# A change to a kernel

A Trainium2 kernel in raw Bass. Each change is traced through the code before it is run; then its result is given, and at the end why.

## The inputs

From the reference program:

~~~python
kernel_name = 'mk_perceiver_d1_seqx_r4_1b18ce'
~~~

The reference program's inputs, by name, type and shape:

~~~text
x: float32 [16, 64, 256]
ctx_1024: float32 [16, 1601, 256]
L0_xattn_Wq: float32 [256, 256]
L0_xattn_bq: float32 [256]
L0_xattn_Wk: float32 [256, 256]
L0_xattn_bk: float32 [256]
L0_xattn_Wv: float32 [256, 256]
L0_xattn_bv: float32 [256]
L0_xattn_Wo: float32 [256, 256]
L0_xattn_bo: float32 [256]
L0_attn_W_in: float32 [1160, 256]
L0_attn_W_conv: float32 [512, 1, 4]
L0_attn_b_conv: float32 [512]
L0_attn_A_log: float32 [8, 64, 64]
L0_attn_D: float32 [8, 64]
L0_attn_dt_bias: float32 [8]
L0_attn_norm_w: float32 [512]
L0_attn_W_out: float32 [256, 512]
L0_ffn_Ws1: float32 [256, 1024]
L0_ffn_bs1: float32 [1024]
L0_ffn_Ws2: float32 [512, 256]
L0_ffn_bs2: float32 [256]
L0_ffn_We1: float32 [12, 256, 1536]
L0_ffn_be1: float32 [12, 1536]
L0_ffn_We2: float32 [12, 768, 256]
L0_ffn_be2: float32 [12, 256]
L0_ffn_Wr: float32 [256, 12]
L0_ffn_br: float32 [12]
~~~

## The kernel

This version passes the check below. Parts that the changes do not touch are left out, as marked.

~~~python
from contextlib import ExitStack
import numpy as np
import concourse.bass as bass
from concourse import mybir
F32 = mybir.dt.float32
F32R = mybir.dt.float32r
BF16 = mybir.dt.bfloat16
U32 = mybir.dt.uint32
ALU = mybir.AluOpType
ACT = mybir.ActivationFunctionType
AX_X = mybir.AxisListType.X
P = 128
NB, L, D = 16, 64, 256
TOK = NB * L
TT = TOK // P
KD = D // P
LN_EPS = 1e-5
S = 1601
H, DH = 16, 16
ROWS = [P] * (S // P) + [S % P]
NT = len(ROWS)
HC = P // DH
# ... lines 23 to 31 stand in the diff
RMS_EPS = 1e-6
FAR = 2.0 ** 100
A_MIN = 1e-25
E, HR, HS = 12, 768, 512
TAU = 1.5
class Chain:
    def __init__(self, eng, sem):
        self.eng, self.sem, self.n = eng, sem, 0
    def did(self, ins):
        self.n += 1
        ins.then_inc(self.sem, 1)
        return self.n
    def wait(self):
        self.eng.wait_ge(self.sem, self.n)
    def link(self, ins):
        self.did(ins)
        self.wait()
def load_inputs(nc, d, sb):
    with ExitStack() as ctx:
# ... lines 51 to 59 left out
        def _(pool):
# ... lines 61 to 66 left out
            c.link(pool.affine_select(out=sb["hmask"][:, :], in_=sb["hmask"][:, :], compare_op=ALU.is_ge,
                                      fill=0.0, base=0, pattern=[[-DH, HC]], channel_multiplier=1))
            c.link(pool.affine_select(out=sb["hmask"][:, :], in_=sb["hmask"][:, :], compare_op=ALU.is_ge,
                                      fill=0.0, base=DH - 1, pattern=[[DH, HC]], channel_multiplier=-1))
        @block.vector
        def _(dve):
            dve.wait_ge(made, 6)
            for i in range(HQ):
                for c in range(KD):
                    ins = nc.vector.tensor_reduce(sb["qmask"][:, c * HQ + i:c * HQ + i + 1], sb["hmask"][:, i::HQ],
                                                  AX_X, ALU.add)
            ins.then_inc(chain, 1)
def layer_norm(nc, sb, tag):
    with ExitStack() as ctx:
# ... lines 81 to 84 left out
        xln = ctx.enter_context(nc.sbuf_tensor(f"{tag}_xln", [P, TT, D], F32))
# ... lines 86 to 94 left out
        def _(dve):
# ... lines 96 to 102 left out
            nc.vector.tensor_scalar(vare[:, :], mv[:, :, 1], LN_EPS, None, ALU.add).then_inc(var_ready, 1)
            dve.wait_ge(rstd_ready, 1)
            for t in range(TT):
                nc.vector.tensor_scalar(xln[:, t, :], sb["x"][:, t, :], mv[:, t, 0:1], rstd[:, t:t + 1],
                                        ALU.subtract, ALU.mult).then_inc(xln_ready, 1)
# ... lines 108 to 127 left out
def query_projection(nc, d, sb, a):
    with ExitStack() as ctx:
        wq = ctx.enter_context(nc.sbuf_tensor("wq", [P, KD, D], F32))
        bq = ctx.enter_context(nc.sbuf_tensor("bq", [P, KD], F32))
        q = ctx.enter_context(nc.sbuf_tensor("q", [P, KD, TOK], F32))
# ... lines 133 to 161 left out
        def _(act):
            act.wait_ge(loaded, 32)
            nc.scalar.mul(bqs[:, :], bq[:, :], DH ** -0.5).then_inc(scaled, 1)
            act.wait_ge(scaled, 1)
            for j in range(2 * KD):
                m, n = j // 2, j % 2
                act.wait_ge(done, j + 1)
                nc.scalar.activation(q[:, m, n * 512:(n + 1) * 512], ps[:, j, :], ACT.Identity,
                                     bias=bqs[:, m:m + 1], scale=DH ** -0.5).then_inc(scaled, 1)
# ... lines 171 to 175 left out
            for j in range(2 * KD):
                m, n = j // 2, j % 2
                dve.wait_ge(high, j + 1)
                part = a["qTh"][:, m, n * 512:(n + 1) * 512].bitcast(F32)
                nc.vector.tensor_tensor(a["qTl"][:, m, n * 512:(n + 1) * 512], q[:, m, n * 512:(n + 1) * 512],
                                        part, ALU.subtract)
def attention(nc, d, sb, a):
    with ExitStack() as ctx:
        def sbuf(name, shape, dt=F32):
            return ctx.enter_context(nc.sbuf_tensor(name, shape, dt))
        def sem(name):
            return ctx.enter_context(nc.semaphore(name))
        ctxT = [sbuf(f"ctxT{b}", [P, KD, S]) for b in range(2)]
        kT = [[sbuf(f"kT{b}{part}", [P, KD, S], F32R) for part in "hl"] for b in range(2)]
        qbd = [[sbuf(f"qbd{b}{part}", [P, KD, HC, L], F32R) for part in "hl"] for b in range(2)]
        prob = sbuf("prob", [P, SLOTS, H, L])
        mx = sbuf("mx", [P, SLOTS, H])
        vb = sbuf("vb", [P, SLOTS, D])
# ... lines 194 to 200 stand in the diff
        ps_k = ctx.enter_context(nc.psum_tensor("ps_k", [P, 512], F32))
        ps_o = ctx.enter_context(nc.psum_tensor("ps_o", [P, 512], F32))
        ctx_loaded = [sem("ctx_loaded0"), sem("ctx_loaded1")]
        qbd_ready = sem("qbd_ready")
        k_product = sem("k_product")
        kh_ready = sem("kh_ready")
        kT_ready = sem("kT_ready")
        v_product = sem("v_product")
        vb_ready = sem("vb_ready")
        scores_ready = sem("scores_ready")
        max_ready = sem("max_ready")
        sub_ready = sem("sub_ready")
        exp_ready = sem("exp_ready")
        half_ready = sem("half_ready")
        z_ready = sem("z_ready")
        rz_ready = sem("rz_ready")
        vn_ready = sem("vn_ready")
        pv_done = sem("pv_done")
# ... lines 219 to 222 left out
        def pairs(eng, batch, tail=None):
            for par in range(2):
                batch(par, par)
            with eng.Fori(1, NB // 2 - 1) as it:
                for par in range(2):
                    batch(it * 2 + par, par)
            for par in range(2):
                batch(NB - 2 + par, par)
            if tail:
                tail()
        def is_first(n):
            return isinstance(n, int) and n == 0
        def is_last(n):
            return isinstance(n, int) and n == NB - 1
        def before(t, par, back):
            i = (NT * par + t - back) % (2 * NT)
            return ROWS[i % NT], SLOT[i], i % 2
        @block.sync
        def _(sp):
            def batch(n, par):
                if not (isinstance(n, int) and n < 2):
                    sp.wait_ge(v_product, (n - 1) * NT)
                sp.dma_start(ctxT[par][:, :, :], d["ctxT"][n].rearrange("(c p) s -> p c s", p=P))\
                  .then_inc(ctx_loaded[par], 16)
            pairs(sp, batch)
        @block.gpsimd
        def _(pool):
            def spread_part(n, par, j):
                c, part = j // 2, j % 2
                src = (a["qTh"], a["qTl"])[part]
                pool.tensor_tensor(
# ... lines 254 to 266 stand in the diff
            def batch(n, par):
                if is_first(n):
                    for j in range(2 * KD):
                        spread_part(0, 0, j)
                for t in range(NT):
                    g = n * NT + t
                    rows, slot, i = before(t, par, 0)
                    pool.wait_ge(exp_ready, g + 1)
                    if not (isinstance(g, int) and g < 2):
# ... lines 276 to 286 stand in the diff
                m, (s0, w) = j % KD, KCH[j // KD]
                act.wait_ge(k_product, n * NK + j + 1)
                nc.scalar.activation(kT[par][0][:, m, s0:s0 + w], ps_k[:, 0:w], ACT.Identity,
                                     bias=a["bk"][:, m:m + 1]).then_inc(kh_ready, 1)
            def batch(n, par):
                if is_first(n):
                    for j in range(NK):
                        keys(0, 0, j)
                for t in range(NT):
                    g = n * NT + t
                    rows, slot, _ = before(t, par, 0)
                    if t < NK and not is_last(n):
                        keys(n + 1, 1 - par, t)
                    act.wait_ge(sub_ready, g + 1)
                    nc.scalar.activation(prob[0:rows, slot, :, :], prob[0:rows, slot, :, :], ACT.Exp)\
                        .then_inc(exp_ready, 1)
            pairs(act, batch)
        @block.tensor
        def _(pe):
            def keys(n, par, j):
                m, (s0, w) = j % KD, KCH[j // KD]
                if j == 0:
                    pe.wait_ge(ctx_loaded[par], (n - par) * 8 + 16)
                if not (is_first(n) and j == 0):
                    pe.wait_ge(kT_ready, n * NK + j)
                for k in range(KD):
                    ins = nc.tensor.matmul(ps_k[:, 0:w], a["wk"][:, k, m * P:(m + 1) * P],
                                           ctxT[par][:, k, s0:s0 + w], start=(k == 0), stop=(k == KD - 1))
                ins.then_inc(k_product, 1)
            def values_product(g, n, par, t, back):
                rows, slot, i = before(t, par, back)
                tile = (NT * par + t - back) % NT
                pe.wait_ge(vn_ready, g + 1)
                if tile == 0 and not is_first(n):
                    pe.wait_ge(o_read, n)
# ... lines 322 to 328 stand in the diff
                ins.then_inc(pv_done, 1)
            def batch(n, par):
                if is_first(n):
                    for j in range(NK):
                        keys(0, 0, j)
                for t in range(NT):
                    g = n * NT + t
                    rows, slot, i = before(t, par, 0)
                    s0 = t * P
                    if not (isinstance(g, int) and g < 2):
                        pe.wait_ge(vb_ready, g - 1)
                    for k in range(KD):
                        ins = nc.tensor.matmul(ps_v[i][0:rows, 0:D], ctxT[par][:, k, s0:s0 + rows],
                                               a["wv"][:, k, :], start=(k == 0), stop=(k == KD - 1))
                    ins.then_inc(v_product, 1)
                    if t == 0:
                        pe.wait_ge(kT_ready, n * NK + NK)
                        pe.wait_ge(qbd_ready, (n + 1) * 2 * KD)
                    if not (isinstance(g, int) and g < 2):
                        pe.wait_ge(sub_ready, g - 1)
                    for c in range(KD):
                        for kp, qp in ((0, 0), (0, 1), (1, 0)):
                            ins = nc.tensor.matmul(ps_s[i][0:rows, c, :], kT[par][kp][:, c, s0:s0 + rows],
# ... lines 352 to 375 stand in the diff
                nc.vector.reciprocal(rz[0:rows, i, :], z[0:rows, i, :]).then_inc(rz_ready, 1)
            def take_output(n):
                o = ps_o[:, :].rearrange("p (c i l) -> p (c i) l", c=KD, i=HQ)
                dve.wait_ge(pv_done, n * NT + NT)
                if not is_first(n):
                    dve.wait_ge(o_read, n)
                nc.vector.tensor_tensor(
                    otmp[:, :, :, :].rearrange("p c i l -> p (c i) l"), o,
                    sb["qmask"][:, :].unsqueeze(2).broadcast_to([P, KD * HQ, L]), ALU.mult).then_inc(o_half, 1)
                dve.wait_ge(o_half, n + 1)
                nc.vector.tensor_reduce(a["oT"][:, :, bass.ds(n * L, L)],
                                        otmp[:, :, :, :].rearrange("p c i l -> p c l i"), AX_X, ALU.add)\
                    .then_inc(o_read, 1)
            def low_keys(n, par, j):
                m, (s0, w) = j % KD, KCH[j // KD]
                dve.wait_ge(kh_ready, n * NK + j + 1)
                nc.vector.scalar_tensor_tensor(out=kT[par][1][:, m, s0:s0 + w], in0=ps_k[:, 0:w],
                                               scalar=a["bk"][:, m:m + 1],
                                               in1=kT[par][0][:, m, s0:s0 + w].bitcast(F32),
                                               op0=ALU.add, op1=ALU.subtract).then_inc(kT_ready, 1)
            def batch(n, par):
                if is_first(n):
                    for j in range(NK):
                        low_keys(0, 0, j)
# ... lines 400 to 431 stand in the diff
    with ExitStack() as ctx:
        ps = ctx.enter_context(nc.psum_tensor("op_ps", [P, TT, 512], F32))
        biased = ctx.enter_context(nc.semaphore("op_biased"))
        done = ctx.enter_context(nc.semaphore("op_done"))
        block = ctx.enter_context(nc.Block())
        @block.tensor
        def _(pe):
            for t in range(TT):
                for c in range(KD):
                    ins = nc.tensor.matmul(ps[:, t, 0:D], a["oT"][:, c, t * P:(t + 1) * P], a["wo"][:, c, :],
                                           start=(c == 0), stop=(c == KD - 1))
                ins.then_inc(done, 1)
        @block.vector
        def _(dve):
            for t in range(TT):
                nc.vector.tensor_tensor(sb["x"][:, t, :], sb["x"][:, t, :], a["bo"][:, :], ALU.add).then_inc(biased, 1)
            for t in range(TT):
                dve.wait_ge(done, t + 1)
                dve.wait_ge(biased, t + 1)
                nc.vector.tensor_tensor(sb["x"][:, t, :], sb["x"][:, t, :], ps[:, t, 0:D], ALU.add)
def ssm_projections(nc, d, sb, m):
    with ExitStack() as ctx:
        def sbuf(name, shape, dt=F32):
            return ctx.enter_context(nc.sbuf_tensor(name, shape, dt))
# ... lines 456 to 462 left out
        convw = sbuf("convw", [P, XC, 4])
        convb = sbuf("convb", [P, XC])
        dtb = sbuf("dtb", [NH, 1])
        conv = sbuf("conv", [P, 2, NB, L])
        dt_v = sbuf("dt_v", [NH, NB, L])
        dt_a = sbuf("dt_a", [NH, NB, L])
        part = [sbuf(f"part{i}", [P, 2, TOK], BF16) for i in range(3)]
        left = sbuf("left", [P, 2, TOK])
        alog = sbuf("alog", [P, XC * UNITS])
# ... lines 472 to 490 left out
        jobs = [("dt", 0)] + [("x", c) for c in range(XC)] + [("b", 0), ("c", 0)] + [("z", c) for c in range(XC)]
        def out_of(eng, j):
            kind, c = jobs[j]
            if kind == "dt":
                eng.wait_ge(dt_act, 2)
            elif kind == "x":
                eng.wait_ge(conv_done, c + 1)
            elif kind in "bc":
                eng.wait_ge(bc_ready, 1 + (kind == "c"))
            else:
                eng.wait_ge(z_ready, c + 1)
        SPLITS = XC + 1
        @block.sync
        def _(sp):
# ... lines 505 to 519 left out
            for c in range(XC):
# ... lines 521 to 526 left out
            for i in range(3):
                sp.dma_start(m["dt3"][NH * i:NH * (i + 1), :], part[i][0:NH, XC % 2, :]).then_inc(moved[XC % 2], 16)
            sp.wait_ge(moved[0], 16 * (12 * XC // 2 + 3))
            sp.wait_ge(moved[1], 16 * 12 * XC // 2)
        @block.gpsimd
        def _(pool):
# ... lines 533 to 535 left out
            c.link(pool.memset(m["fold"][:, :, :], 0.0))
# ... lines 537 to 541 left out
            flat = m["fold"][:, :, :].rearrange("p j k -> p (j k)")
            for e in range(2):
                c.link(pool.memset(flat[NS * e:NS * (e + 1), e::34], 1.0))
# ... lines 545 to 548 left out
        def _(pe):
            pe.wait_ge(loaded, 14 * 16)
            for j, (kind, c) in enumerate(jobs):
# ... lines 552 to 555 left out
                rows = NH if kind == "dt" else P
                for n in range(2):
                    for k in range(KD):
                        ins = nc.tensor.matmul(ps[j % 4][0:rows, n, :], w[:, k, :],
# ... lines 560 to 562 left out
        def banks(j, rows=P):
            return ps[j % 4][0:rows, :, :].rearrange("p a s -> p (a s)")
        @block.scalar
        def _(act):
            ac = Chain(act, a_chain)
            act.wait_ge(loaded, 14 * 16)
            ac.did(nc.scalar.activation(alog[:, :], alog[:, :], ACT.Exp))
# ... lines 570 to 575 left out
            dc.link(nc.scalar.activation(e, e, ACT.Exp, scale=-1.0))
            dc.link(nc.scalar.activation(e, e, ACT.Ln, bias=1.0))
            for c in range(XC):
# ... lines 579 to 583 left out
                if c >= 1:
                    act.wait_ge(conv_done, c)
                    nc.scalar.activation(m["xs"][:, c - 1, :],
                                         conv[:, (c - 1) % 2, :, :].rearrange("p b l -> p (b l)"),
                                         ACT.Silu).then_inc(x_ready, 1)
            act.wait_ge(conv_done, XC)
            nc.scalar.activation(m["xs"][:, XC - 1, :], conv[:, (XC - 1) % 2, :, :].rearrange("p b l -> p (b l)"),
# ... lines 591 to 595 left out
            for s in range(SPLITS):
                rows = NH if s == XC else P
                src = dt_a[:, :, :].rearrange("p b l -> p (b l)") if s == XC else m["xs"][:, s, :]
                if s == XC:
# ... lines 600 to 604 left out
                nc.scalar.copy(part[0][0:rows, s % 2, :], src).then_inc(hi_ready, 1)
                act.wait_ge(left_ready, s + 1)
                nc.scalar.copy(part[1][0:rows, s % 2, :], left[0:rows, s % 2, :]).then_inc(mid_ready, 1)
        @block.vector
        def _(dve):
            cc = Chain(dve, conv_chain)
            for c in range(XC):
                dve.wait_ge(conv_bias, c + 1)
                x4 = banks(c + 1).rearrange("p (b l) -> p b l", b=NB)
                for k in range(1, 4):
                    out = conv[:, c % 2, :, k:L]
                    ins = nc.vector.scalar_tensor_tensor(out=out, in0=x4[:, :, 0:L - k],
                                                         scalar=convw[:, c, 3 - k:4 - k], in1=out,
                                                         op0=ALU.mult, op1=ALU.add)
# ... lines 619 to 622 left out
            nc.vector.scalar_tensor_tensor(out=dt_a[:, :, :], in0=dt_v[:, :, :], scalar=0.0, in1=dt_a[:, :, :],
                                           op0=ALU.max, op1=ALU.add).then_inc(dt_ready, 1)
            dve.wait_ge(dt_ready, 1)
            nc.vector.memset(dt_a[:, :, 0:1], FAR).then_inc(dt_ready, 1)
            for j, name in ((XC + 1, "BT"), (XC + 2, "CT")):
                dve.wait_ge(product, j + 1)
                nc.vector.tensor_copy(m[name][:, :], banks(j)).then_inc(bc_ready, 1)
            dve.wait_ge(a_chain, 1)
            nc.vector.tensor_scalar(m["A"][:, :], alog[:, :], -1.0, -A_MIN, ALU.mult, ALU.min)
            for s in range(SPLITS):
                rows = NH if s == XC else P
                src = dt_a[:, :, :].rearrange("p b l -> p (b l)") if s == XC else m["xs"][:, s, :]
                dve.wait_ge(hi_ready, s + 1)
                if s >= 2:
                    dve.wait_ge(lo_ready, s - 1)
                nc.vector.tensor_tensor(left[0:rows, s % 2, :], src, part[0][0:rows, s % 2, :], ALU.subtract)\
                    .then_inc(left_ready, 1)
                dve.wait_ge(mid_ready, s + 1)
                nc.vector.tensor_tensor(part[2][0:rows, s % 2, :], left[0:rows, s % 2, :],
                                        part[1][0:rows, s % 2, :], ALU.subtract).then_inc(lo_ready, 1)
def state_space(nc, sb, m):
    with ExitStack() as ctx:
        def sbuf(name, shape, dt=F32):
# ... lines 646 to 655 stand in the diff
        dt_ready = sem("m_dt_ready")
        xb_ready = sem("m_xb_ready")
        decay_ready = sem("m_decay_ready")
        inp_ready = sem("m_inp_ready")
        state_ready = sem("m_state_ready")
        seen_ready = sem("m_seen_ready")
        folded = sem("m_folded")
        y_skip = sem("m_y_skip")
# ... lines 664 to 751 stand in the diff
        rr = ctx.enter_context(nc.sbuf_tensor("so_rr", [P, TT], F32))
        ps_m = ctx.enter_context(nc.psum_tensor("so_ps_m", [P, 512], F32))
        ps = ctx.enter_context(nc.psum_tensor("so_ps", [P, 4, 512], F32))
        squared = ctx.enter_context(nc.semaphore("so_squared"))
        scaled = ctx.enter_context(nc.semaphore("so_scaled"))
        summed = ctx.enter_context(nc.semaphore("so_summed"))
        mean_ready = ctx.enter_context(nc.semaphore("so_mean_ready"))
        rr_ready = ctx.enter_context(nc.semaphore("so_rr_ready"))
        product = ctx.enter_context(nc.semaphore("so_product"))
        added = ctx.enter_context(nc.semaphore("so_added"))
        block = ctx.enter_context(nc.Block())
        @block.scalar
        def _(act):
            for c in range(XC):
                nc.scalar.activation(m["xs"][:, c, :], m["yg"][:, c, :], ACT.Square).then_inc(squared, 1)
        @block.tensor
        def _(pe):
            pe.wait_ge(squared, XC)
            for t in range(TT):
                for c in range(XC):
                    ins = nc.tensor.matmul(ps_m[:, t:t + 1], m["xs"][:, c, t * P:(t + 1) * P], m["ones"][:, :],
                                           start=(c == 0), stop=(c == XC - 1))
            ins.then_inc(summed, 1)
            pe.wait_ge(scaled, XC)
            for t in range(TT):
                if t >= 4:
                    pe.wait_ge(added, t - 3)
                for c in range(XC):
                    ins = nc.tensor.matmul(ps[:, t % 4, 0:D], m["yg"][:, c, t * P:(t + 1) * P], m["w_out"][:, c, :],
                                           start=(c == 0), stop=(c == XC - 1))
                ins.then_inc(product, 1)
        @block.vector
        def _(dve):
            for c in range(XC):
                nc.vector.tensor_scalar(m["w_out"][:, c, :], m["w_out"][:, c, :], m["nw"][:, c:c + 1], None, ALU.mult)\
                    .then_inc(scaled, 1)
            dve.wait_ge(summed, 1)
            nc.vector.tensor_scalar(ms[:, :], ps_m[:, 0:TT], 1.0 / DI, RMS_EPS, ALU.mult, ALU.add)\
                .then_inc(mean_ready, 1)
            dve.wait_ge(rr_ready, 1)
            for t in range(TT):
                dve.wait_ge(product, t + 1)
                nc.vector.scalar_tensor_tensor(out=sb["x"][:, t, :], in0=ps[:, t % 4, 0:D], scalar=rr[:, t:t + 1],
                                               in1=sb["x"][:, t, :], op0=ALU.mult, op1=ALU.add).then_inc(added, 1)
# ... lines 796 to 799 left out
def router(nc, d, sb, f):
    with ExitStack() as ctx:
        def sbuf(name, shape, dt=F32):
            return ctx.enter_context(nc.sbuf_tensor(name, shape, dt))
# ... lines 804 to 807 left out
        be2 = sbuf("be2", [E, D])
        bs2 = sbuf("bs2", [P, D])
# ... lines 810 to 819 left out
        wT = sbuf("wT", [E, TOK])
# ... lines 821 to 843 left out
        def _(pe):
# ... lines 845 to 856 left out
            for t in range(TT):
                if t >= 4:
                    pe.wait_ge(added, t - 3)
                nc.tensor.matmul(ps_b[:, t % 4, 0:D], wT[:, t * P:(t + 1) * P], be2[:, :], start=True, stop=True)\
                    .then_inc(bias_product, 1)
        @block.scalar
        def _(act):
            nc.scalar.copy(f["xh"][:, :, :], sb["xlnT"][:, :, :]).then_inc(high, 1)
            act.wait_ge(diff_ready, 1)
            nc.scalar.activation(ex[:, :], diff[:, :], ACT.Exp).then_inc(ex_ready, 1)
# ... lines 867 to 869 left out
        def _(dve):
            c = Chain(dve, chain)
            dve.wait_ge(loaded, 64)
            for t in range(TT):
                c.did(nc.vector.tensor_tensor(sb["x"][:, t, :], sb["x"][:, t, :], bs2[:, :], ALU.add))
            dve.wait_ge(product, 1)
            c.link(nc.vector.tensor_tensor(logit[:, :, :], ps_l[:, 0:TT * E].rearrange("p (t e) -> p t e", t=TT),
                                           br[:, :].unsqueeze(1).broadcast_to([P, TT, E]), ALU.add))
            c.link(nc.vector.tensor_scalar(logit[:, :, :], logit[:, :, :], 1.0 / TAU, None, ALU.mult))
# ... lines 879 to 887 left out
            c.link(nc.vector.tensor_scalar(den[:, :], ex[:, :], 1.0, None, ALU.add))
            c.link(nc.vector.reciprocal(w2[:, :, 0], den[:, :]))
            c.link(nc.vector.tensor_tensor(w2[:, :, 1], ex[:, :], w2[:, :, 0], ALU.mult))
            dve.wait_ge(iota_ready, 1)
            for t in range(TT):
                for i in range(2):
                    c.did(nc.vector.tensor_scalar(pick[:, t, i, :], iot[:, :], atf[:, t, i:i + 1], w2[:, t, i:i + 1],
                                                  ALU.is_equal, ALU.mult))
            c.wait()
            nc.vector.tensor_tensor(f["w"][:, :, :], pick[:, :, 0, :], pick[:, :, 1, :], ALU.add).then_inc(w_ready, 1)
            for t in range(TT):
                dve.wait_ge(bias_product, t + 1)
                nc.vector.tensor_tensor(sb["x"][:, t, :], sb["x"][:, t, :], ps_b[:, t % 4, 0:D], ALU.add)\
                    .then_inc(added, 1)
def experts(nc, d, sb, f):
    with ExitStack() as ctx:
        def sbuf(name, shape, dt=F32):
            return ctx.enter_context(nc.sbuf_tensor(name, shape, dt))
# ... lines 906 to 911 left out
        w2 = [sbuf(f"w2_{b}", [P, CH, D]) for b in range(2)]
# ... lines 913 to 929 left out
        def experts_of(eng, one, tail=None):
            one(None, 0)
            one(0, 1)
            with eng.Fori(0, E // 2 - 1) as it:
# ... lines 934 to 936 left out
            if tail:
                tail()
# ... lines 939 to 949 left out
        def is_last(e):
            return isinstance(e, int) and e == E - 1
# ... lines 952 to 954 left out
        def _(sp):
            def load_w1(e, b):
                if e is None:
                    src, dst = d["ws1"], w1[0][:, :, 0:2 * HS]
                else:
                    src, dst = d["we1"][e], w1[b][:, :, :]
                    if not (isinstance(e, int) and e == 0):
                        sp.wait_ge(split_done, pieces_before(e - 1))
                sp.dma_start(dst, src.rearrange("(c p) n -> p c n", p=P)).then_inc(w1_loaded[b], 16)
            def load_rest(e, b):
# ... lines 965 to 968 left out
                if not (isinstance(e, int) and e == 0):
# ... lines 970 to 972 left out
            def load(e, b):
# ... lines 974 to 976 left out
                if not is_last(e):
# ... lines 978 to 983 left out
        def _(pe):
            def down(e, half, b):
                ch, first = CS if e is None else CH, chunks_before(e, half)
                for i in range(ch):
                    pe.wait_ge(hid_done, first + i + 1)
                    for tt in range(4):
                        ins = nc.tensor.matmul(ps_y[half][:, tt // 2, (tt % 2) * D:(tt % 2 + 1) * D],
# ... lines 991 to 1019 left out
        def _(act):
# ... lines 1021 to 1025 left out
            def one(e, b):
# ... lines 1027 to 1032 left out
                for half in range(2):
                    first = chunks_before(e, half)
                    for i in range(ch):
# ... lines 1036 to 1040 left out
                        if half == 1 and not is_last(e):
# ... lines 1042 to 1045 left out
        def _(pool):
# ... lines 1047 to 1051 left out
            def one(e, b):
# ... lines 1053 to 1055 left out
                if not is_last(e):
# ... lines 1057 to 1061 left out
        def _(dve):
            def one(e, b):
                for half in range(2):
# ... lines 1065 to 1067 left out
                    for i in range(ch):
                        dve.wait_ge(gelu_done, first + i + 1)
                        nc.vector.scalar_tensor_tensor(out=hid[:, half, i, :], in0=ps_a[i % 2][:, :],
                                                       scalar=b1[b][:, i:i + 1], in1=gel[:, i % 2, :],
                                                       op0=ALU.add, op1=ALU.mult).then_inc(hid_done, 1)
                for half in range(2):
                    step = step_of(e, half)
                    dve.wait_ge(down_done, step + 1)
                    for tt in range(4):
# ... lines 1077 to 1079 left out
                        y = ps_y[half][:, tt // 2, (tt % 2) * D:(tt % 2 + 1) * D]
                        if e is None:
                            ins = nc.vector.tensor_tensor(sb["x"][:, t, :], sb["x"][:, t, :], y, ALU.add)
                        else:
                            ins = nc.vector.scalar_tensor_tensor(
                                out=sb["x"][:, t, :], in0=y,
                                scalar=f["w"][:, t, bass.ds(e, 1)], in1=sb["x"][:, t, :],
                                op0=ALU.mult, op1=ALU.add)
                        ins.then_inc(added, 1)
            experts_of(dve, one)
def perceiver_layer(nc, d):
    with ExitStack() as ctx:
        def sbuf(name, shape, dt=F32, to=ctx):
            return to.enter_context(nc.sbuf_tensor(name, shape, dt))
        sb = {"x": sbuf("x_sb", [P, TT, D]), "xlnT": sbuf("xlnT", [P, KD, TOK]), "ident": sbuf("ident", [P, P]),
              "hmask": sbuf("hmask", [P, HC]), "qmask": sbuf("qmask", [P, KD * HQ]),
# ... lines 1096 to 1098 left out
        with ExitStack() as part:
            a = {n: sbuf(n, s, F32R if n[:2] == "qT" else F32, to=part) for n, s in (
                ("qTh", [P, KD, TOK]), ("qTl", [P, KD, TOK]), ("oT", [P, KD, TOK]), ("wk", [P, KD, D]), ("wv", [P, KD, D]),
                ("wo", [P, KD, D]), ("bk", [P, KD]), ("bv", [P, D]), ("bo", [P, D]))}
# ... lines 1103 to 1106 left out
        with ExitStack() as part:
            m = {n: sbuf(n, s, dt, to=part) for n, s, dt in (
                ("xs", [P, XC, TOK], F32), ("yg", [P, XC, TOK], F32), ("BT", [P, TOK], F32), ("CT", [P, TOK], F32),
                ("A", [P, XC * UNITS], F32), ("xs3", [96, 4 * XC, TOK], BF16), ("dt3", [3 * NH, TOK], BF16),
                ("sel", [96, 16, 2, NS], BF16), ("seldt", [3 * NH, NH, P], BF16), ("fold", [P, 16, 32], F32),
                ("ones", [P, 1], F32), ("dskip", [P, XC], F32), ("nw", [P, XC], F32), ("w_out", [P, XC, D], F32))}
# ... lines 1113 to 1116 left out
        with ExitStack() as part:
            f = {"w": sbuf("w_tok", [P, TT, E], to=part),
                 "xh": sbuf("xh", [P, KD, TOK], F32R, to=part), "xl": sbuf("xl", [P, KD, TOK], F32R, to=part)}
            router(nc, d, sb, f)
            experts(nc, d, sb, f)
def kernel(**inputs):
# ... lines 1123 to 1129 left out
    lay = {
        "x": g["x"].reshape(TOK, D),
# ... lines 1132 to 1135 left out
        "w_conv": g["L0_attn_W_conv"].reshape(XC, P, 4).transpose(1, 0, 2),
        "b_conv": by_feature(g["L0_attn_b_conv"]),
        "a_log": g["L0_attn_A_log"].reshape(NH, HD // 2, 2, NS).transpose(2, 3, 0, 1).reshape(P, XC * UNITS),
# ... lines 1139 to 1151 left out
    d["out"] = nc.dram_tensor("out_0_dram", (TOK, D), _mybir.dt.float32, kind="ExternalOutput").ap()
    perceiver_layer(nc, d)
    r = _run(nc, [arrays], core_ids=[0])
    return r.results[0]["out_0_dram"].reshape(NB, L, D)
~~~

## The check

Each version is built for the chip and then run in the instruction-level simulator with its race detector on. The run must end, and the outputs must be finite and agree with the reference within bounds. A version can fail by a data race, a semaphore race, a deadlock, NaN or inf, wrong values, a read of memory that it has not written, or a refusal by the build. The simulator fills memory that was never written with NaN and refuses most reads of bytes that still belong to an earlier tile.

## Change 1, to the kernel above

~~~diff
--- before.py
+++ after.py
@@ -23,9 +23,10 @@
 HQ = 4
 KCH = [(0, 401), (401, 400), (801, 400), (1201, 400)]
 NK = KD * len(KCH)
-SLOTS = 4
-SLOT = [k for _ in range(6) for k in range(3)] + [k for _ in range(2) for k in range(4)]
-LAG = 2
+SLOTS = 5
+SLOT = [k for _ in range(4) for k in range(4)] + [k for _ in range(2) for k in range(5)]
+SUM_LAG = 2
+LAG = 3
 DI, NS, NH, HD = 512, 64, 8, 64
 XC = DI // P
 UNITS = P // 2
@@ -194,7 +195,7 @@
         half = sbuf("half", [P, 2, H, L // 2])
         z = sbuf("z", [P, 2, H])
         rz = sbuf("rz", [P, 2, H])
-        vn = sbuf("vn", [P, 2, D])
+        vn = sbuf("vn", [P, SLOTS, D])
         otmp = sbuf("otmp", [P, KD, HQ, L])
         ps_s = [ctx.enter_context(nc.psum_tensor(f"ps_s{i}", [P, 2, 512], F32)) for i in range(2)]
         ps_v = [ctx.enter_context(nc.psum_tensor(f"ps_v{i}", [P, 512], F32)) for i in range(2)]
@@ -254,13 +255,13 @@
                     qbd[par][part][:, c, :, :],
                     src[:, c, bass.ds(n * L, L)].bitcast(F32).unsqueeze(1).broadcast_to([P, HC, L]),
                     sb["hmask"][:, :].unsqueeze(2).broadcast_to([P, HC, L]), ALU.mult).then_inc(qbd_ready, 1)
-            def scale_values(g, par, t, back=1):
-                rows, slot, i = before(t, par, back)
+            def scale_values(g, par, t):
+                rows, slot, i = before(t, par, SUM_LAG)
                 pool.wait_ge(rz_ready, g + 1)
                 pool.wait_ge(vb_ready, g + 1)
-                if not (isinstance(g, int) and g < 2):
-                    pool.wait_ge(pv_done, g - 1)
-                pool.tensor_tensor(vn[0:rows, i, :].rearrange("p (h e) -> p h e", h=H),
+                if not (isinstance(g, int) and g < 4):
+                    pool.wait_ge(pv_done, g - 3)
+                pool.tensor_tensor(vn[0:rows, slot, :].rearrange("p (h e) -> p h e", h=H),
                                    vb[0:rows, slot, :].rearrange("p (h e) -> p h e", h=H),
                                    rz[0:rows, i, :].unsqueeze(2).broadcast_to([rows, H, DH]), ALU.mult)\
                     .then_inc(vn_ready, 1)
@@ -276,11 +277,14 @@
                         pool.wait_ge(z_ready, g - 1)
                     pool.tensor_tensor(half[0:rows, i, :, :], prob[0:rows, slot, :, 0:L // 2],
                                        prob[0:rows, slot, :, L // 2:L], ALU.add).then_inc(half_ready, 1)
-                    if not (isinstance(g, int) and g < 1):
-                        scale_values(g - 1, par, t)
-                    if t in (4, 6, 8, 10) and not is_last(n):
-                        spread_part(n + 1, 1 - par, t // 2 - 2)
-            pairs(pool, batch, lambda: scale_values(NB * NT - 1, 0, 0))
+                    if not (isinstance(g, int) and g < SUM_LAG):
+                        scale_values(g - SUM_LAG, par, t)
+                    if t in (5, 7, 9, 11) and not is_last(n):
+                        spread_part(n + 1, 1 - par, (t - 5) // 2)
+            def tail():
+                for k in range(SUM_LAG):
+                    scale_values(NB * NT - SUM_LAG + k, 0, k)
+            pairs(pool, batch, tail)
         @block.scalar
         def _(act):
             def keys(n, par, j):
@@ -322,7 +326,7 @@
                 for q in range(H // HQ):
                     j, c = q % 2, q // 2
                     ins = nc.tensor.matmul(ps_o[64 * j:64 * j + 64, c * HQ * L:(c + 1) * HQ * L],
-                                           vn[0:rows, i, HQ * DH * q:HQ * DH * (q + 1)],
+                                           vn[0:rows, slot, HQ * DH * q:HQ * DH * (q + 1)],
                                            prob[0:rows, slot, HQ * q:HQ * (q + 1), :].rearrange("p h l -> p (h l)"),
                                            start=(tile == 0 and c == 0), stop=(tile == NT - 1),
                                            skip_group_check=True)
@@ -352,24 +356,24 @@
                                                    qbd[par][qp][:, c, :, :].rearrange("p h l -> p (h l)"),
                                                    start=(kp == qp), stop=(kp == 1))
                     ins.then_inc(scores_ready, 1)
+                    if not (isinstance(g, int) and g < LAG):
+                        values_product(g - LAG, n - 1 if t < LAG else n, par, t, LAG)
                     if t < NK and not is_last(n):
                         keys(n + 1, 1 - par, t)
-                    if not (isinstance(g, int) and g < LAG):
-                        values_product(g - LAG, n - 1 if t < LAG else n, par, t, LAG)
             def tail():
                 for k in range(LAG):
                     values_product(NB * NT - LAG + k, NB - 1, 0, k, LAG)
             pairs(pe, batch, tail)
         @block.vector
         def _(dve):
-            def sum_tile(g, par, t, back=1):
-                rows, slot, i = before(t, par, back)
+            def sum_tile(g, par, t):
+                rows, slot, i = before(t, par, SUM_LAG)
                 dve.wait_ge(half_ready, g + 1)
                 if not (isinstance(g, int) and g < 2):
                     dve.wait_ge(rz_ready, g - 1)
                 nc.vector.tensor_reduce(z[0:rows, i, :], half[0:rows, i, :, :], AX_X, ALU.add).then_inc(z_ready, 1)
-            def invert_tile(g, par, t, back=1):
-                rows, slot, i = before(t, par, back)
+            def invert_tile(g, par, t):
+                rows, slot, i = before(t, par, SUM_LAG)
                 dve.wait_ge(z_ready, g + 1)
                 if not (isinstance(g, int) and g < 2):
                     dve.wait_ge(vn_ready, g - 1)
@@ -400,32 +404,35 @@
                 for t in range(NT):
                     g = n * NT + t
                     rows, slot, i = before(t, par, 0)
-                    early = isinstance(g, int) and g < 3
+                    early = isinstance(g, int) and g < 4
+                    summed = not (isinstance(g, int) and g < SUM_LAG)
+                    if summed:
+                        sum_tile(g - SUM_LAG, par, t)
                     dve.wait_ge(v_product, g + 1)
                     if not early:
-                        dve.wait_ge(vn_ready, g - 2)
+                        dve.wait_ge(vn_ready, g - 3)
                     nc.vector.tensor_tensor(vb[0:rows, slot, :], ps_v[i][0:rows, 0:D], a["bv"][0:rows, :], ALU.add)\
                         .then_inc(vb_ready, 1)
-                    if t == LAG and not is_first(n):
-                        take_output(n - 1)
+                    if summed:
+                        invert_tile(g - SUM_LAG, par, t)
                     scores = ps_s[i][0:rows, :, :].rearrange("p c (h l) -> p (c h) l", h=HC)
                     dve.wait_ge(scores_ready, g + 1)
                     nc.vector.tensor_reduce(mx[0:rows, slot, :], scores, AX_X, ALU.max).then_inc(max_ready, 1)
-                    if not (isinstance(g, int) and g < 1):
-                        sum_tile(g - 1, par, t)
+                    if t < NK and not is_last(n):
+                        low_keys(n + 1, 1 - par, t)
                     dve.wait_ge(max_ready, g + 1)
                     if not early:
-                        dve.wait_ge(pv_done, g - 2)
+                        dve.wait_ge(pv_done, g - 3)
                     nc.vector.tensor_tensor(prob[0:rows, slot, :, :], scores,
                                             mx[0:rows, slot, :].unsqueeze(2).broadcast_to([rows, H, L]),
                                             ALU.subtract).then_inc(sub_ready, 1)
-                    if not (isinstance(g, int) and g < 1):
-                        invert_tile(g - 1, par, t)
-                    if t < NK and not is_last(n):
-                        low_keys(n + 1, 1 - par, t)
+                    if t == LAG - 1 and not is_first(n):
+                        take_output(n - 1)
             def tail():
-                sum_tile(NB * NT - 1, 0, 0)
-                invert_tile(NB * NT - 1, 0, 0)
+                for k in range(SUM_LAG):
+                    g = NB * NT - SUM_LAG + k
+                    sum_tile(g, 0, k)
+                    invert_tile(g, 0, k)
                 take_output(NB - 1)
             pairs(dve, batch, tail)
 def output_projection(nc, sb, a):
@@ -646,10 +653,11 @@
             return ctx.enter_context(nc.sbuf_tensor(name, shape, dt))
         def sem(name):
             return ctx.enter_context(nc.semaphore(name))
-        decay = sbuf("decay", [P, 2, TOK])
-        inp = sbuf("inp", [P, 4, TOK])
-        state = sbuf("state", [P, 2, TOK])
-        seen = sbuf("seen", [P, 2, TOK])
+        DECAYS, INPS, STATES, SEEN = 2, 4, 4, 4
+        decay = sbuf("decay", [P, DECAYS, TOK])
+        inp = sbuf("inp", [P, INPS, TOK])
+        state = sbuf("state", [P, STATES, TOK])
+        seen = sbuf("seen", [P, SEEN, TOK])
         ps_dt = ctx.enter_context(nc.psum_tensor("ps_dt", [P, 2, 512], F32))
         ps_x = [ctx.enter_context(nc.psum_tensor(f"ps_x{i}", [P, 2, 512], F32)) for i in range(2)]
         ps_y = ctx.enter_context(nc.psum_tensor("ps_y", [P, 2, 512], F32))
@@ -664,88 +672,116 @@
         y_out = sem("m_y_out")
         block = ctx.enter_context(nc.Block())
         order = [(2 * (k // 32) + k % 2, (k % 32) // 2) for k in range(UNITS)]
+        FOLD_LAG = 4
         def flat(t):
             return t[:, :, :].rearrange("p a s -> p (a s)")
-        def after(chunk, k):
-            return chunk * UNITS + k + 1
+        def chunks(eng, chunk, tail=None):
+            chunk(0)
+            with eng.Fori(1, XC) as c:
+                chunk(c)
+            if tail:
+                tail()
+        def has(c, k, back):
+            return k >= back or not isinstance(c, int)
         @block.tensor
         def _(pe):
-            def fold(c, k):
+            def fold(c, k, g):
                 q, j = order[k]
-                pe.wait_ge(seen_ready, after(c, k))
+                pe.wait_ge(seen_ready, g + 1)
+                if k == 0 and not isinstance(c, int):
+                    pe.wait_ge(y_skip, c)
                 for n in range(2):
                     ins = nc.tensor.matmul(ps_y[32 * q:32 * q + 32, n, :], m["fold"][:, j, :],
-                                           seen[:, k % 2, n * 512:(n + 1) * 512],
+                                           seen[:, k % SEEN, n * 512:(n + 1) * 512],
                                            start=(j == 0), stop=(j == 15), skip_group_check=True)
                 ins.then_inc(folded, 1)
-            with pe.Fori(0, XC) as c:
+            def chunk(c):
                 for k in range(UNITS):
                     q, j = order[k]
+                    g = c * UNITS + k
                     if k % 32 == 0:
-                        if k:
-                            pe.wait_ge(decay_ready, after(c, k) - 1)
+                        if has(c, k, 1):
+                            pe.wait_ge(decay_ready, g)
                         for n in range(2):
                             ins = nc.tensor.matmul(ps_dt[:, n, :], m["seldt"][:, c * 2 + k // 32, :],
                                                    m["dt3"][:, n * 512:(n + 1) * 512], start=True, stop=True)
                         ins.then_inc(dt_ready, 1)
-                    if k >= 2:
-                        pe.wait_ge(inp_ready, after(c, k) - 2)
+                    if has(c, k, 2):
+                        pe.wait_ge(inp_ready, g - 1)
                     for n in range(2):
                         ins = nc.tensor.matmul(ps_x[k % 2][:, n, :],
                                                m["sel"][:, j, :, :].rearrange("p e s -> p (e s)"),
                                                m["xs3"][:, c * 4 + q, n * 512:(n + 1) * 512], start=True, stop=True)
                     ins.then_inc(xb_ready, 1)
-                    if k >= 3:
-                        fold(c, k - 3)
-                for k in range(UNITS - 3, UNITS):
-                    fold(c, k)
-                pe.wait_ge(y_skip, c + 1)
+                    if has(c, k, FOLD_LAG):
+                        fold(c, (k - FOLD_LAG) % UNITS, g - FOLD_LAG)
+            def tail():
+                for k in range(UNITS - FOLD_LAG, UNITS):
+                    fold(XC - 1, k, (XC - 1) * UNITS + k)
+            chunks(pe, chunk, tail)
         @block.scalar
         def _(act):
-            with act.Fori(0, XC) as c:
+            def chunk(c):
                 for k in range(UNITS):
                     q, j = order[k]
+                    g = c * UNITS + k
                     if k % 32 == 0:
                         act.wait_ge(dt_ready, c * 2 + k // 32 + 1)
-                    if k >= 2:
-                        act.wait_ge(state_ready, after(c, k) - 2)
-                    nc.scalar.activation(decay[:, k % 2, :], flat(ps_dt), ACT.Exp,
+                    if has(c, k, DECAYS):
+                        act.wait_ge(state_ready, g - DECAYS + 1)
+                    nc.scalar.activation(decay[:, k % DECAYS, :], flat(ps_dt), ACT.Exp,
                                          scale=m["A"][:, bass.ds(c * UNITS + 16 * q + j, 1)]).then_inc(decay_ready, 1)
+            chunks(act, chunk)
         @block.vector
         def _(dve):
-            def scan(c, k):
-                dve.wait_ge(inp_ready, after(c, k))
-                dve.wait_ge(decay_ready, after(c, k))
-                if k >= 2:
-                    dve.wait_ge(seen_ready, after(c, k) - 2)
-                nc.vector.tensor_tensor_scan(state[:, k % 2, :], decay[:, k % 2, :], inp[:, k % 4, :], 0.0,
-                                             ALU.mult, ALU.add).then_inc(state_ready, 1)
-            with dve.Fori(0, XC) as c:
-                for k in range(UNITS):
-                    dve.wait_ge(xb_ready, after(c, k))
-                    if k >= 4:
-                        dve.wait_ge(state_ready, after(c, k) - 4)
-                    nc.vector.tensor_tensor(inp[:, k % 4, :], flat(ps_x[k % 2]), m["BT"][:, :], ALU.mult)\
-                        .then_inc(inp_ready, 1)
-                    if k >= 1:
-                        scan(c, k - 1)
-                scan(c, UNITS - 1)
-                dve.wait_ge(folded, after(c, UNITS - 1))
+            def scan(c, k, g):
+                dve.wait_ge(inp_ready, g + 1)
+                dve.wait_ge(decay_ready, g + 1)
+                if k >= STATES or not isinstance(c, int):
+                    dve.wait_ge(seen_ready, g - STATES + 1)
+                nc.vector.tensor_tensor_scan(state[:, k % STATES, :], decay[:, k % DECAYS, :], inp[:, k % INPS, :],
+                                             0.0, ALU.mult, ALU.add).then_inc(state_ready, 1)
+            def take_output(c):
+                dve.wait_ge(folded, c * UNITS + UNITS)
                 x = m["xs"][:, bass.ds(c, 1), :].rearrange("p a s -> p (a s)")
                 nc.vector.scalar_tensor_tensor(out=x, in0=x, scalar=m["dskip"][:, bass.ds(c, 1)], in1=flat(ps_y),
                                                op0=ALU.mult, op1=ALU.add).then_inc(y_skip, 1)
+            def gate_output(c):
                 dve.wait_ge(y_skip, c + 1)
+                x = m["xs"][:, bass.ds(c, 1), :].rearrange("p a s -> p (a s)")
                 y = m["yg"][:, bass.ds(c, 1), :].rearrange("p a s -> p (a s)")
                 nc.vector.tensor_tensor(y, x, y, ALU.mult).then_inc(y_out, 1)
+            def chunk(c):
+                for k in range(UNITS):
+                    g = c * UNITS + k
+                    dve.wait_ge(xb_ready, g + 1)
+                    if has(c, k, INPS):
+                        dve.wait_ge(state_ready, g - INPS + 1)
+                    nc.vector.tensor_tensor(inp[:, k % INPS, :], flat(ps_x[k % 2]), m["BT"][:, :], ALU.mult)\
+                        .then_inc(inp_ready, 1)
+                    if has(c, k, 1):
+                        scan(c, (k - 1) % UNITS, g - 1)
+                    if not isinstance(c, int):
+                        if k == FOLD_LAG - 1:
+                            take_output(c - 1)
+                        if k == FOLD_LAG:
+                            gate_output(c - 1)
+            def tail():
+                scan(XC - 1, UNITS - 1, XC * UNITS - 1)
+                take_output(XC - 1)
+                gate_output(XC - 1)
+            chunks(dve, chunk, tail)
         @block.gpsimd
         def _(pool):
-            with pool.Fori(0, XC) as c:
+            def chunk(c):
                 for k in range(UNITS):
-                    pool.wait_ge(state_ready, after(c, k))
-                    if k >= 2:
-                        pool.wait_ge(folded, after(c, k) - 2)
-                    pool.tensor_tensor(seen[:, k % 2, :], state[:, k % 2, :], m["CT"][:, :], ALU.mult)\
+                    g = c * UNITS + k
+                    pool.wait_ge(state_ready, g + 1)
+                    if has(c, k, SEEN):
+                        pool.wait_ge(folded, g - SEEN + 1)
+                    pool.tensor_tensor(seen[:, k % SEEN, :], state[:, k % STATES, :], m["CT"][:, :], ALU.mult)\
                         .then_inc(seen_ready, 1)
+            chunks(pool, chunk)
 def ssm_output(nc, sb, m):
     with ExitStack() as ctx:
         ms = ctx.enter_context(nc.sbuf_tensor("so_ms", [P, TT], F32))
~~~

### Trace

1. Hunks in order.
- Constants: SLOTS 4→5, a new SLOT list, SUM_LAG=2, LAG 2→3.
- vn: two buffers become SLOTS.
- Pool scale_values: lag 2, vn indexed by slot, pv_done threshold g-3.
- Pool batch: spread_part at t 5, 7, 9, 11; new tail.
- PE values_product reads vn by slot, and is issued before keys.
- DVE attention: sum_tile/invert_tile at lag 2, thresholds g-3, low_keys moved before the subtract, take_output at t=2, new tail.
- state_space: state and seen go from 2 to 4 buffers; chunk 0 is peeled and chunks 1..3 loop without draining; fold lag is 4; take_output and gate_output move into the next chunk.

2. Slot table. S=1601 gives 12 tiles of 128 and one of 65, so NT=13 and the period is 26. The new list has 16+10=26 entries. Positions 0..15 cycle 0-3, and 16..25 cycle 0-4. Does any slot return sooner than four tiles? Position 16 (slot 0) follows 12, a distance of 4; 19 (slot 3) follows 15, also 4; 20 is slot 4; 21 follows 16, distance 5. On wrapping, 26 (slot 0) follows 21, distance 5. The minimum is four, so each slot needs proof that tile g-4 is finished.

3. Slot reuse at tile g.
- vb: `dve.wait_ge(vn_ready, g - 3)` means scaling through g-4 is done.
- prob: `dve.wait_ge(pv_done, g - 3)` means PV through g-4. The Pool read of that slot (half g-4) was already awaited by sum_tile(g-4).
- vn: `pool.wait_ge(pv_done, g - 3)`, with g the scaled tile, again gives g-4.
- First guarded trip: g=4, slot 0, waits for 1, which is tile 0. Correct.
- mx: max(g) follows scores_ready(g), and PE issued those scores only after sub_ready >= g-1, so sub(g-4) has finished.

4. Parity buffers half, z, rz. half(g) waits z_ready >= g-1, so sum(g-2) is done. sum(g-2) waits rz_ready >= g-3, so invert(g-4) has read z. invert(g-2) waits vn_ready >= g-3, so scale(g-4) has read rz. The index i%2 matches the parity of g because 26 is even.

5. Could the longer lag form a cycle? At trip g:
- DVE: sum(g-2), vb(g), invert(g-2), max(g), low_keys, sub(g), and take_output at t=2.
- PE: V(g), scores(g), values(g-3), keys.
- ACT: keys, exp(g). Pool: half(g), scale(g-2).

half(g) needs sum(g-2), the first DVE item of trip g, which needs only half(g-2). values(g-3) needs scale(g-3), in Pool trip g-1, which needs exp(g-1) and invert(g-3), both served by DVE trip g-1. DVE trip g-1 holds low_keys, which needs PE keys of trip g-1, behind values(g-4). That needs Pool trip g-2 and so DVE trip g-2. sub(g) needs pv(g-4), in PE trip g-1. Every edge points to an earlier trip or earlier item, so no cycle closes.

6. Moving low_keys before sub: ACT issues keys(t) before exp(g), and its wait is on k_product, not on sub(g). PE keys at trip g follow scores(g), which need only sub(g-2), and values(g-3), covered above. No cycle.

7. Output hand-over, batch n. At t=2, PE values(g-3) is tile 13n-1, the last of batch n-1. take_output(n-1) waits `pv_done` >= 13n, exactly that. At t=3 PE starts tile 0 and waits o_read >= n, which take_output(n-1) supplies. ps_o is thus never read while written. `n - 1 if t < LAG else n` pairs with tiles 10, 11, 12 for t<3.

8. kT and qbd across batches. ACT writes kT[1-par] after k_product of keys(n+1,0), which PE issues after all batch n-1 scores; the Trainium skill's TensorE page says MATMULs complete in program order. spread_part(n+1) at t=5 follows exp_ready(g), hence scores(g). (t-5)//2 for 5, 7, 9, 11 gives 0..3, four parts; PE's `(n + 1) * 2 * KD` matches.

9. Tails, 208 tiles. DVE sums and inverts 206 and 207. invert(206) needs vn_ready 205 and invert(207) needs 206, both from the Pool main loop (scale 205 in trip 207). Pool's tail scales 206 and 207; before(k,0,2) gives positions 24 and 25. PE's tail does 205..207 as tiles 10..12. take_output(15) waits 208. All counts close.

10. Space. Attention per partition: ctxT 25616, kT 51232, qbd 16384, prob 20480, vb and vn 10240, remaining about 6.7 KB, about 131 KB. With a (32776) and the visible sb (16960) it is about 180 KB, against about 208 KiB usable. state_space holds 57344 in buffers plus about 89 KB of m and 17 KB of sb. Both fit, and PSUM tensors are unchanged.

11. state_space buffers, g=64c+k. inp(g) waits state_ready >= g-3 (scan g-4, modulus 4). decay(g) waits state_ready >= g-1 (scan g-2, modulus 2). scan(g) waits seen_ready >= g-3 (modulus 4). seen(g) waits folded >= g-3 (modulus 4). x matmul g waits inp_ready >= g-1 (ps_x modulus 2). Since 64 divides by 4 and 2, k indexing continues across chunks. The guards drop only when c is the integer 0 with small k; the tail scan has k=63, so it still waits.

12. ps_dt: at k=32 and later k=0, PE waits decay_ready >= g, so all older exponentials have read it. ACT waits dt_ready >= 2c+k//32+1, matching two increments per chunk.

13. Chunk seam, c=1. PE trip 67 folds (3-4)%64=63, raising folded to 64. DVE at k=3 does inp(67), scan(66), then take_output(0), waiting folded >= 64. PE emits xb(67) before that fold, and the fold needs seen(63), from scan(63) at DVE trip 64; no cycle. PE trip 68 is fold k=0 and waits y_skip >= c=1, supplied by take_output(0). So `start=(j == 0)` on ps_y never meets unread data: every later fold follows that wait. gate_output(0) at k=4 waits y_skip >= 1 before reading xs.

14. Depth: seen(g) needs fold(g-4), in PE trip g, which needs inp(g-2) from DVE trip g-2. scan(g) in DVE trip g+1 needs seen(g-4), hence fold(g-8). Order holds. Tail: PE folds 252..255, DVE scans 255, then waits folded 256 and y_skip 4. The totals agree.

15. Legality: instruction kinds and operand memories are as before; Pool still touches only SBUF. Chunk 0 and the tail use integer offsets; the loop uses c-1 with c in 1..3, within bounds. The removed `after` has no printed user left. Each semaphore here has one incrementing engine.

16. No fault found. The riskiest new access is fold k=0 restarting ps_y while the previous chunk's output is taken inside the next chunk; `pe.wait_ge(y_skip, c)` closes it. In attention it is five-slot reuse at distance four, closed by the g-3 waits. The forecast is a pass, with remaining doubt over unseen lines.

Verdict before the run: it passes the check (chance of passing: 88 in 100).

### Result

The version passed the check.

## Why change 1 passed

A near version deadlocked:

~~~text
DeadlockException: Deadlock detected!
simulate(): machine quiescent with 13 timeline(s) still parked — deadlock:
  Core 0: DVE waits for PE, PE waits for DVE.
  The program has branches, so an instruction said to be still to come may never run.
  Core 0: DVE is stuck at I-6766 (EventSemaphore, just before kernel.py:760): m_xb_ready (Sem161) is 68 and must be >= 69. PE I-5042 (Matmult, kernel.py:712) adds 1 on each pass of its loop, and PE is stuck in that loop at I-5083; 63 more instructions would add to it.
[cut]
~~~

From that version to this one:

~~~diff
--- before.py
+++ after.py
@@ -673,5 +673,5 @@
         block = ctx.enter_context(nc.Block())
         order = [(2 * (k // 32) + k % 2, (k % 32) // 2) for k in range(UNITS)]
-        FOLD_LAG = 3
+        FOLD_LAG = 4
         def flat(t):
             return t[:, :, :].rearrange("p a s -> p (a s)")
@@ -763,7 +763,7 @@
                         scan(c, (k - 1) % UNITS, g - 1)
                     if not isinstance(c, int):
-                        if k == FOLD_LAG + 2:
+                        if k == FOLD_LAG - 1:
                             take_output(c - 1)
-                        if k == FOLD_LAG + 3:
+                        if k == FOLD_LAG:
                             gate_output(c - 1)
             def tail():
~~~

The most breakable place is the chunk seam in `state_space`. PE and DVE each run in order there and wait on each other. PE's fold of unit 0 waits `pe.wait_ge(y_skip, c)`, and only `take_output(c - 1)` on DVE raises `y_skip`. The rule, from the code: DVE must reach that call without needing an `xb_ready` that PE gives only after that fold.

In this version, with c=1, `if k == FOLD_LAG - 1:` puts the call at k=3, after `xb_ready` >= 68. Its `folded` >= 64 comes from fold 63 in PE trip 67, issued after x product 67. PE meets the `y_skip` wait only in trip 68.

The near version has `FOLD_LAG = 3` and the call at k=5. PE emits x product 67, making `xb_ready` 68, then meets fold 0 of chunk 1 in the same trip, likely the place I-5083. DVE at k=4 needs 69 and cannot reach k=5. That is the printed "m_xb_ready (Sem161) is 68 and must be >= 69".

By the same count, lag 4 with the call still at k=5 would need 70 while PE stops at 69 (not run). So the placement relative to the lag decides.

On a chip. No chip run of this version is shown, and a pass in the simulator leaves that open.

The trace in hindsight. The forecast was right. Step 13 decided it: it counts fold 63 in PE trip 67 after xb(67), `take_output(0)` at DVE k=3, and the `y_skip` wait at trip 68, which is exactly the order the near version lacks. Step 16 then names the same wait.

Step 5 is false where it says sum(g-2) "needs only half(g-2)". `dve.wait_ge(rz_ready, g - 1)`, called with g-2, also needs `rz_ready` >= g-3, which is invert(g-4), as step 4 itself counts. That invert is earlier on DVE, so no cycle follows. Step 6 is too narrow where it says scores(g) "need only sub(g-2)": at t=0 they also wait on `kT_ready` and `qbd_ready`. Both counts are raised in the previous batch, or before the first tile for batch 0, so again no cycle follows.

The other numbers recount correctly. Step 10's sb total rests partly on left-out lines. The pass settles the doubt over those lines for the simulator only.

To carry over. When a drain at a loop's end is moved into the next iteration, count the trip in which the producer blocks on the hand-over semaphore, and check that the consumer reaches its release using only increments issued before that block.
